# A change to a kernel

A Trainium2 kernel in Tile for eight cores. Each change is traced through the code before it is run; then its result is given, and at the end why.

## The inputs

From the reference program:

~~~python
kernel_name = 'mk_xattn_ffn_d1_seqx_r4_c1189e'
~~~

The reference program's inputs, by name, type and shape, before any split over the cores:

~~~text
x: bfloat16 [16, 112, 256]
ctx_1024: bfloat16 [16, 375, 256]
L0_xattn_Wq: bfloat16 [256, 256]
L0_xattn_bq: bfloat16 [256]
L0_xattn_Wk: bfloat16 [256, 256]
L0_xattn_bk: bfloat16 [256]
L0_xattn_Wv: bfloat16 [256, 256]
L0_xattn_bv: bfloat16 [256]
L0_ffn_w_router: bfloat16 [256, 8]
L0_ffn_w_gating: bfloat16 [256, 8]
L0_ffn_w_gate: bfloat16 [8, 256, 1024]
L0_ffn_w_up: bfloat16 [8, 256, 1024]
L0_ffn_w_down: bfloat16 [8, 1024, 256]
~~~

## The kernel

This version passes the check below.

~~~python
import math
import concourse.bass as bass
import concourse.tile as tile
from concourse import mybir
from concourse.masks import make_identity
BF = mybir.dt.bfloat16
F32 = mybir.dt.float32
ALU = mybir.AluOpType
ACT = mybir.ActivationFunctionType
AX = mybir.AxisListType
ET = mybir.EngineType
T = 112
D = 256
E = 8
F = 1024
KEYS = (128, 128, 119)
def input_shard_spec():
    all8 = ("core_a", "core_b", "hbm")
    return {
        "x": (all8, None, None),
        "ctx_1024": (all8, None, None),
    }
def kernel(tc, ins, outs):
    nc = tc.nc
    with (
        tc.sbuf_pool(name="const", bufs=1) as cp,
        tc.sbuf_pool(name="wts", bufs=1) as wp,
        tc.sbuf_pool(name="work", bufs=2) as sp,
        tc.sbuf_pool(name="stream", bufs=4) as st,
        tc.psum_pool(name="acc", bufs=1) as pacc,
        tc.psum_pool(name="pg", bufs=3) as pg,
        tc.psum_pool(name="pu", bufs=3) as pu,
    ):
        with tc.manual_schedule(engines={ET.PE, ET.DVE, ET.Activation, ET.Pool, ET.SP}):
            body(tc, nc, ins, outs, cp, wp, sp, st, pacc, pg, pu)
def body(tc, nc, ins, outs, cp, wp, sp, st, pacc, pg, pu):
    out = outs[0]
    x_d, ctx_d = ins["x"], ins["ctx_1024"]
    groups = [list(range(8))]
    x_sb = cp.tile([T, 2, D], BF, name="x_sb")
    ctx_sb = [cp.tile([128, 3, D], BF, name=f"ctx{h}") for h in range(2)]
    wq, wk, wv = (cp.tile([128, 2, D], BF, name=n) for n in ("wq", "wk", "wv"))
    bq = cp.tile([128, 2], BF, name="bq")
    bv = cp.tile([T, D], BF, name="bv")
    wr = cp.tile([128, 2, 16], BF, name="wr")
    def load_ctx(h, part, eng):
        c = ctx_sb[h]
        if part == 0:
            eng.dma_start(out=c[:, 0:2, :], in_=ctx_d[h, 0:256, :].rearrange("(p t) d -> p t d", t=2))
        else:
            eng.dma_start(out=c[0:119, 2, :], in_=ctx_d[h, 256:375, :])
    def load_w(w, n):
        nc.sync.dma_start(out=w[:], in_=ins["L0_xattn_" + n][:, :].rearrange("(k p) d -> p k d", p=128))
    ident = cp.tile([128, 128], BF, name="ident")
    make_identity(nc, ident[:])
    warm = cp.tile([128, 512], BF, name="warm")
    nc.vector.memset(warm[:], 0.0)
    mhalf = cp.tile([T, 1], F32, name="mhalf")
    nc.vector.memset(mhalf[:], -0.5)
    scr = cp.tile([T, 1], F32, name="scr")
    nc.scalar.activation(scr[:], mhalf[:], ACT.Exp)
    nc.sync.dma_start(out=x_sb[:], in_=x_d[:, :, :].rearrange("b t d -> t b d"))
    load_ctx(0, 0, nc.sync)
    load_ctx(0, 1, nc.sync)
    load_w(wk, "Wk")
    load_w(wq, "Wq")
    load_w(wv, "Wv")
    with nc.allow_non_contiguous_dma(reason="small bias"):
        nc.sync.dma_start(out=bq[:], in_=ins["L0_xattn_bq"][:].rearrange("(k p) -> p k", p=128))
    load_ctx(1, 0, nc.sync)
    load_ctx(1, 1, nc.sync)
    with nc.allow_non_contiguous_dma(reason="small bias"):
        nc.sync.dma_start(out=bv[:], in_=ins["L0_xattn_bv"][:].partition_broadcast(T))
        nc.sync.dma_start(out=wr[:, :, 0:8], in_=ins["L0_ffn_w_router"][:, :].rearrange("(k p) e -> p k e", p=128))
        nc.sync.dma_start(out=wr[:, :, 8:16], in_=ins["L0_ffn_w_gating"][:, :].rearrange("(k p) e -> p k e", p=128))
    wg_sb, wu_sb, wd_sb = [], [], []
    for e in range(E):
        wg = wp.tile([128, 2, F], BF, name=f"wg{e}")
        wu = wp.tile([128, 2, F], BF, name=f"wu{e}")
        wd = wp.tile([128, 8, D], BF, name=f"wd{e}")
        wg_sb.append(wg)
        wu_sb.append(wu)
        wd_sb.append(wd)
    def load_g(e):
        nc.sync.dma_start(out=wg_sb[e][:], in_=ins["L0_ffn_w_gate"][e].rearrange("(k p) f -> p k f", p=128))
    def load_u(e):
        nc.sync.dma_start(out=wu_sb[e][:], in_=ins["L0_ffn_w_up"][e].rearrange("(k p) f -> p k f", p=128))
    def load_d(e):
        nc.sync.dma_start(out=wd_sb[e][:], in_=ins["L0_ffn_w_down"][e].rearrange("(k p) d -> p k d", p=128))
    load_g(0)
    load_g(1)
    load_g(2)
    load_u(0)
    load_u(1)
    load_d(0)
    load_u(2)
    load_d(1)
    load_d(2)
    for e in range(3, E):
        load_g(e)
        load_u(e)
        load_d(e)
    accb = [pacc.tile([128, 512], F32, name=f"acc{h}") for h in range(2)]
    acc = [a[:, 0:2 * T].rearrange("p (a t) -> p a t", a=2) for a in accb]
    def warmup(n, cols=224):
        for _ in range(n):
            nc.tensor.matmul(accb[1][:, 0:cols], lhsT=warm[:, 0:128], rhs=warm[:, 0:cols], start=True, stop=True, skip_group_check=True)
    x1 = [cp.tile([T, D], F32, name=f"x1_{h}") for h in range(2)]
    xnT = cp.tile([128, 2, 2, T], BF, name="xnT")
    xs = cp.tile([128, E, 2, 2, T], BF, name="xs")
    S = [dict(), dict()]
    def stats(h, src, key):
        s = S[h]
        stt = sp.tile([T, 6], F32, name="bnst")
        nc.vector.bn_stats(out=stt[:], in_=src)
        mv = sp.tile([T, 2], F32, name="bnmv")
        nc.vector.bn_aggr(out=mv[:], in_=stt[:])
        ve = sp.tile([T, 1], F32, name="ve")
        nc.vector.tensor_scalar_add(ve[:], mv[:, 1:2], 1e-5)
        rstd = sp.tile([T, 1], F32, name="rstd")
        nc.gpsimd.tensor_tensor(out=rstd[:], in0=ve[:], in1=mhalf[:], op=ALU.pow)
        s[key] = (mv, rstd)
    def norm(h, src, key):
        mv, rstd = S[h][key]
        xn = sp.tile([T, D], BF, name="xn")
        nc.vector.tensor_scalar(out=xn[:], in0=src, scalar1=mv[:, 0:1], scalar2=rstd[:], op0=ALU.subtract, op1=ALU.mult)
        S[h]["xn"] = xn
    def norm_T(h):
        tp = pg.tile([128, 2, T], BF, name="g")
        for k in range(2):
            nc.tensor.transpose(tp[:, k, :], S[h]["xn"][:, k * 128:(k + 1) * 128], ident[:T, :T])
        S[h]["tp"] = tp
    def xT_copy(h):
        S[h]["xT"] = sp.tile([128, 2, T], BF, name="xT")
        nc.vector.tensor_copy(S[h]["xT"][:], S[h]["tp"][:])
    def xnT_copy(h):
        nc.vector.tensor_copy(xnT[:, :, h, :], S[h]["tp"][:])
    def xb(h):
        S[h]["xb"] = sp.tile([T, D], F32, name="xb")
        nc.gpsimd.tensor_add(S[h]["xb"][:], x_sb[:, h, :], bv[:])
    def ctxT(h):
        cT = sp.tile([128, 2, 384], BF, name="cT")
        S[h]["cT"] = cT
        S[h]["cps"] = []
        for k in range(2):
            cps = pu.tile([128, 384], BF, name="u")
            S[h]["cps"].append(cps)
            for t in range(3):
                n = KEYS[t]
                nc.tensor.transpose(cps[:, t * 128:t * 128 + n], ctx_sb[h][:n, t, k * 128:(k + 1) * 128], ident[:n, :n])
    def cT_evac(h, k, eng):
        dst, src = S[h]["cT"][:, k, 0:375], S[h]["cps"][k][:, 0:375]
        if eng == "v":
            nc.vector.tensor_copy(dst, src)
        else:
            nc.scalar.copy(dst, src)
    def kT_(h, d):
        cT = S[h]["cT"]
        if d == 0:
            S[h]["kT"] = sp.tile([128, 2, 384], BF, name="kT")
        kps = pu.tile([128, 375], F32, name="u")
        for k in range(2):
            nc.tensor.matmul(kps[:], lhsT=wk[:, k, d * 128:(d + 1) * 128], rhs=cT[:, k, 0:375], start=k == 0, stop=k == 1)
        nc.scalar.mul(S[h]["kT"][:, d, 0:375], kps[:], 1.0 / 16)
    def q_mm(h):
        q_ps = pg.tile([128, 2, T], F32, name="g")
        for c in range(2):
            for k in range(2):
                nc.tensor.matmul(q_ps[:, c, :], lhsT=wq[:, k, c * 128:(c + 1) * 128], rhs=S[h]["xT"][:, k, :], start=k == 0, stop=k == 1)
        S[h]["q_ps"] = q_ps
    def q_evac(h):
        qT = sp.tile([128, 2, T], BF, name="qT")
        nc.vector.tensor_add(qT[:], S[h]["q_ps"][:], bq[:].unsqueeze(2).to_broadcast([128, 2, T]))
        S[h]["qT"] = qT
    def scores(h):
        qT, kT = S[h]["qT"], S[h]["kT"]
        s_ps = pg.tile([T, 375], F32, name="g")
        for k in range(2):
            nc.tensor.matmul(s_ps[:], lhsT=qT[:, k, :], rhs=kT[:, k, 0:375], start=k == 0, stop=k == 1)
        S[h]["s"] = s_ps
    def rowmax(h):
        nm = sp.tile([T, 1], F32, name="nm")
        nc.vector.reduce_max(out=nm[:], in_=S[h]["s"][:], axis=AX.X, negate=True)
        S[h]["nm"] = nm
    def v_(h, part):
        cT = S[h]["cT"]
        if "v" not in S[h]:
            S[h]["v"] = sp.tile([128, 3, D], BF, name="v_sb")
        v_sb = S[h]["v"]
        if part == 0:
            v_ps = pu.tile([128, 2, D], F32, name="u")
            for t in range(2):
                for k in range(2):
                    nc.tensor.matmul(v_ps[:, t, :], lhsT=cT[:, k, t * 128:(t + 1) * 128], rhs=wv[:, k, :], start=k == 0, stop=k == 1)
            nc.scalar.copy(v_sb[:, 0:2, :], v_ps[:])
        else:
            v_ps2 = pu.tile([128, D], F32, name="u")
            for k in range(2):
                nc.tensor.matmul(v_ps2[:119, :], lhsT=cT[:, k, 256:375], rhs=wv[:, k, :], start=k == 0, stop=k == 1)
            nc.scalar.copy(v_sb[:119, 2, :], v_ps2[:119, :])
    def exps(h):
        s_ps, nm = S[h]["s"], S[h]["nm"]
        p_sb = sp.tile([T, 384], BF, name="p_sb")
        rs = sp.tile([T, 1], F32, name="rs")
        nc.scalar.activation(p_sb[:, 0:375], s_ps[:], ACT.Exp, bias=nm[:], scale=1.0, accum_out=rs[:])
        S[h]["p"], S[h]["rs"] = p_sb, rs
    def pT_(h):
        p_sb = S[h]["p"]
        pT = sp.tile([128, 3, T], BF, name="pT")
        pt_ps = pg.tile([128, 2, T], BF, name="g")
        for t in range(2):
            nc.tensor.transpose(pt_ps[:, t, :], p_sb[:, t * 128:(t + 1) * 128], ident[:T, :T])
        nc.vector.tensor_copy(pT[:, 0:2, :], pt_ps[:])
        pt2 = pg.tile([128, T], BF, name="g")
        nc.tensor.transpose(pt2[:119, :], p_sb[:, 256:375], ident[:T, :T])
        nc.scalar.copy(pT[:119, 2, :], pt2[:119, :])
        rinv = sp.tile([T, 1], F32, name="rinv")
        nc.vector.reciprocal(rinv[:], S[h]["rs"][:])
        S[h]["pT"], S[h]["rinv"] = pT, rinv
    def av(h):
        pT, v_sb = S[h]["pT"], S[h]["v"]
        o_ps = pg.tile([T, D], F32, name="g")
        for t in range(3):
            n = KEYS[t]
            nc.tensor.matmul(o_ps[:], lhsT=pT[:n, t, :], rhs=v_sb[:n, t, :], start=t == 0, stop=t == 2)
        S[h]["o"] = o_ps
    def x1_(h):
        nc.vector.scalar_tensor_tensor(out=x1[h][:], in0=S[h]["o"][:], scalar=S[h]["rinv"][:], in1=S[h]["xb"][:], op0=ALU.mult, op1=ALU.add)
    def logits(h):
        l_ps = pu.tile([T, 2, 8], F32, name="u")
        for k in range(2):
            nc.tensor.matmul(l_ps[:].rearrange("t a e -> t (a e)"), lhsT=xnT[:, k, h, :], rhs=wr[:, k, :], start=k == 0, stop=k == 1)
        S[h]["l"] = l_ps
    def r_sub(h):
        l_ps = S[h]["l"]
        mx = sp.tile([T, 2], F32, name="mx")
        nc.vector.reduce_max(out=mx[:], in_=l_ps[:], axis=AX.X)
        lm = sp.tile([T, 2, 8], F32, name="lm")
        nc.vector.tensor_scalar(out=lm[:, 0, :], in0=l_ps[:, 0, :], scalar1=mx[:, 0:1], scalar2=-1.0, op0=ALU.subtract, op1=ALU.add)
        nc.vector.tensor_scalar(out=lm[:, 1, :], in0=l_ps[:, 1, :], scalar1=mx[:, 1:2], scalar2=10.0, op0=ALU.subtract, op1=ALU.mult)
        nc.vector.tensor_scalar_add(lm[:, 1, :], lm[:, 1, :], -1.0)
        S[h]["lm"] = lm
    def r_silu(h):
        sl = sp.tile([T, 2, 8], F32, name="sl")
        nc.scalar.activation(sl[:], S[h]["lm"][:], ACT.Silu)
        S[h]["sl"] = sl
    def r_exp(h):
        lm, sl = S[h]["lm"], S[h]["sl"]
        ry = sp.tile([T, 2, 8], F32, name="ry")
        nc.vector.reciprocal(ry[:], lm[:])
        sg = sp.tile([T, 2, 8], F32, name="rsg")
        nc.vector.tensor_mul(sg[:], sl[:], ry[:])
        om = sp.tile([T, 2, 8], F32, name="om")
        nc.vector.tensor_scalar(out=om[:], in0=sg[:], scalar1=-1.0, scalar2=1.0, op0=ALU.mult, op1=ALU.add)
        nc.vector.reciprocal(om[:], om[:])
        er = sp.tile([T, 2, 8], F32, name="er")
        nc.vector.tensor_mul(er[:], sg[:], om[:])
        S[h]["er"] = er
    def r_cw(h):
        er = S[h]["er"]
        ss = sp.tile([T, 2], F32, name="ss")
        nc.vector.reduce_sum(out=ss[:], in_=er[:], axis=AX.X)
        pr = sp.tile([T, 8], F32, name="pr")
        psm = sp.tile([T, 1], F32, name="psm")
        nc.vector.scalar_tensor_tensor(out=pr[:], in0=er[:, 0, :], scalar=1.0, in1=er[:, 1, :], op0=ALU.mult, op1=ALU.mult, accum_out=psm[:])
        den = sp.tile([T, 1], F32, name="den")
        nc.vector.tensor_scalar(out=den[:], in0=ss[:, 0:1], scalar1=ss[:, 1:2], scalar2=1e-9, op0=ALU.mult, op1=ALU.mult)
        nc.vector.tensor_add(den[:], den[:], psm[:])
        rden = sp.tile([T, 1], F32, name="rden")
        nc.vector.reciprocal(rden[:], den[:])
        cw = sp.tile([T, 8], BF, name="cw")
        nc.vector.tensor_scalar_mul(cw[:], pr[:], rden[:])
        S[h]["cw"] = cw
    def r_bc(h, e0, ne, eng):
        cw = S[h]["cw"]
        cb = pu.tile([128, ne, T], F32, name="u")
        for i in range(ne):
            nc.tensor.matmul(cb[:, i, :], lhsT=cw[:, e0 + i:e0 + i + 1].to_broadcast([T, 128]), rhs=ident[:T, :T], start=True, stop=True)
        if eng == "v":
            for k in range(2):
                nc.vector.tensor_mul(xs[:, e0:e0 + ne, k, h, :], cb[:], xnT[:, k, h, :].unsqueeze(1).to_broadcast([128, ne, T]))
        else:
            cbs = sp.tile([128, ne, T], BF, name="cbs")
            nc.scalar.copy(cbs[:], cb[:])
            for k in range(2):
                nc.gpsimd.tensor_mul(xs[:, e0:e0 + ne, k, h, :], cbs[:], xnT[:, k, h, :].unsqueeze(1).to_broadcast([128, ne, T]))
    hs = {}
    sgs = {}
    def rhs_of(base, hsel):
        return base[:, hsel, :] if hsel < 2 else base.rearrange("p h t -> p (h t)")
    def gate(e, hsel, f0, tanh=False):
        w = T if hsel < 2 else 2 * T
        nf = 448 // w
        g = pg.tile([128, nf, w], F32, name="g")
        for i in range(nf):
            f = f0 + i
            for k in range(2):
                nc.tensor.matmul(g[:, i, :], lhsT=wg_sb[e][:, k, f * 128:(f + 1) * 128], rhs=rhs_of(xnT[:, k, :, :], hsel), start=k == 0, stop=k == 1)
        sg = st.tile([128, nf, w], BF, name="sg", bufs=12)
        if tanh:
            th = st.tile([128, nf, w], F32, name="th", bufs=2)
            nc.scalar.activation(th[:], g[:], ACT.Tanh, scale=0.5)
            nc.vector.scalar_tensor_tensor(out=sg[:], in0=th[:], scalar=1.0, in1=g[:], op0=ALU.add, op1=ALU.mult)
        else:
            nc.scalar.activation(sg[:], g[:], ACT.Silu)
        sgs[e, hsel, f0] = (sg, tanh)
    def up(e, hsel, f0):
        w = T if hsel < 2 else 2 * T
        nf = 448 // w
        u = pu.tile([128, nf, w], F32, name="u")
        for i in range(nf):
            f = f0 + i
            for k in range(2):
                nc.tensor.matmul(u[:, i, :], lhsT=wu_sb[e][:, k, f * 128:(f + 1) * 128], rhs=rhs_of(xs[:, e, k, :, :], hsel), start=k == 0, stop=k == 1)
        if (e, hsel) not in hs:
            hs[e, hsel] = st.tile([128, 8, w], BF, name="h", bufs=8)
        sg, tanh = sgs.pop((e, hsel, f0))
        dst = hs[e, hsel][:, f0:f0 + nf, :]
        if tanh:
            nc.vector.scalar_tensor_tensor(out=dst, in0=sg[:], scalar=0.5, in1=u[:], op0=ALU.mult, op1=ALU.mult)
        else:
            nc.vector.tensor_mul(dst, sg[:], u[:])
    started = set()
    def down(e, hsel, fs, last=False):
        for f in fs:
            for h in ((0, 1) if hsel == 2 else (hsel,)):
                src = hs[e, hsel]
                r = src[:, f, h * T:(h + 1) * T] if hsel == 2 else src[:, f, :]
                for c in range(2):
                    nc.tensor.matmul(acc[h][:, c, :], lhsT=wd_sb[e][:, f, c * 128:(c + 1) * 128], rhs=r,
                                     start=h not in started, stop=last and f == 7, skip_group_check=True)
                    started.add(h)
    mine = [cp.tile([128, D], BF, name=f"mine{h}") for h in range(2)]
    every = [cp.tile([128, 8, D], BF, name=f"every{h}") for h in range(2)]
    fin = {}
    def oT_evac(h):
        oT = sp.tile([128, 2, T], BF, name="oT")
        nc.scalar.copy(oT[:], acc[h])
        S[h]["oT"] = oT
    def fin_start(h):
        fin[h] = pu.tile([T, D], F32, name="u")
    def fin_down(e, h, fs):
        for f in fs:
            nc.tensor.matmul(fin[h][:], lhsT=hs[e, h][:, f, :], rhs=wd_sb[e][:, f, :], start=f == 0, stop=False, skip_group_check=True)
    def fin_acc(h):
        for c in range(2):
            nc.tensor.matmul(fin[h][:, c * 128:(c + 1) * 128], lhsT=S[h]["oT"][:, c, :], rhs=ident[:], start=False, stop=True, skip_group_check=True)
    def fin_out(cc, h):
        nc.vector.tensor_add(mine[h][:T, :], fin[h][:], x1[h][:])
        inc = cc.remote_dma_broadcast_einops(every[h][:], mine[h][:], remote_sem=cc.sems[h], repeat="R p f -> S p R f")
        cc.wait_inc(cc.sems[h], inc, acquire=[every[h][:]])
        nc.sync.dma_start(out=out[:, :, :].rearrange("(r b) t d -> b t r d", b=2)[h], in_=every[h][:T, :, :])
    A, B = 0, 1
    warmup(5, 448)
    stats(A, x_sb[:, A, :], "ln1")
    ctxT(A)
    cT_evac(A, 0, "s")
    cT_evac(A, 1, "v")
    stats(B, x_sb[:, B, :], "ln1")
    norm(A, x_sb[:, A, :], "ln1")
    xb(A)
    xb(B)
    warmup(1)
    kT_(A, 0)
    norm_T(A)
    xT_copy(A)
    kT_(A, 1)
    norm(B, x_sb[:, B, :], "ln1")
    q_mm(A)
    q_evac(A)
    v_(A, 0)
    norm_T(B)
    scores(A)
    ctxT(B)
    cT_evac(B, 0, "v")
    cT_evac(B, 1, "s")
    xT_copy(B)
    v_(A, 1)
    rowmax(A)
    q_mm(B)
    q_evac(B)
    exps(A)
    kT_(B, 0)
    kT_(B, 1)
    pT_(A)
    v_(B, 1)
    av(A)
    x1_(A)
    scores(B)
    v_(B, 0)
    stats(A, x1[A][:], "ln2")
    rowmax(B)
    exps(B)
    norm(A, x1[A][:], "ln2")
    warmup(10)
    norm_T(A)
    xnT_copy(A)
    logits(A)
    pT_(B)
    r_sub(A)
    gate(0, A, 0)
    r_silu(A)
    av(B)
    x1_(B)
    gate(0, A, 4)
    stats(B, x1[B][:], "ln2")
    r_exp(A)
    norm(B, x1[B][:], "ln2")
    r_cw(A)
    gate(1, A, 0)
    gate(1, A, 4)
    norm_T(B)
    xnT_copy(B)
    logits(B)
    gate(2, A, 0)
    r_bc(A, 0, 2, "v")
    r_sub(B)
    r_silu(B)
    gate(2, A, 4)
    r_exp(B)
    up(0, A, 0)
    r_cw(B)
    up(0, A, 4)
    r_bc(A, 2, 3, "s")
    gate(0, B, 0)
    up(1, A, 0)
    gate(0, B, 4)
    up(1, A, 4)
    r_bc(B, 0, 2, "v")
    down(0, A, range(8))
    gate(1, B, 0)
    up(0, B, 0)
    r_bc(A, 5, 3, "s")
    r_bc(B, 2, 3, "s")
    gate(1, B, 4)
    up(0, B, 4)
    down(1, A, range(8))
    up(2, A, 0)
    gate(2, B, 0)
    up(1, B, 0)
    down(0, B, range(8))
    r_bc(B, 5, 3, "s")
    up(2, A, 4)
    gate(2, B, 4)
    up(1, B, 4)
    for h in range(2):
        nc.gpsimd.memset(mine[h][:], 0.0)
    down(2, A, range(8))
    up(2, B, 0)
    up(2, B, 4)
    down(1, B, range(8))
    prev = (2, B)
    for e in range(3, 6):
        for c in range(4):
            gate(e, 2, 2 * c)
            up(e, 2, 2 * c)
            down(prev[0], prev[1], (2 * c, 2 * c + 1))
        prev = (e, 2)
    with tc.collective(replica_groups=groups, shared_outs=[every[0][:], every[1][:]], sems=2) as cc:
        gate(6, 0, 0)
        up(6, 0, 0)
        down(5, 2, range(0, 4))
        gate(6, 0, 4)
        up(6, 0, 4)
        down(5, 2, range(4, 8))
        gate(7, 0, 0)
        up(7, 0, 0)
        gate(7, 0, 4)
        up(7, 0, 4)
        down(6, 0, range(8), last=True)
        oT_evac(0)
        gate(6, 1, 0)
        up(6, 1, 0)
        fin_start(0)
        fin_down(7, 0, range(0, 4))
        gate(6, 1, 4)
        fin_down(7, 0, range(4, 8))
        fin_acc(0)
        fin_out(cc, 0)
        up(6, 1, 4)
        gate(7, 1, 0)
        gate(7, 1, 4)
        up(7, 1, 0)
        up(7, 1, 4)
        down(6, 1, range(8), last=True)
        oT_evac(1)
        fin_start(1)
        fin_down(7, 1, range(8))
        fin_acc(1)
        fin_out(cc, 1)
~~~

## The check

Each version is built for the chip and then run in the instruction-level simulator with its race detector on. The run must end, and the outputs must be finite and agree with the reference within bounds. A version can fail by a data race, a semaphore race, a deadlock, NaN or inf, wrong values, a read of memory that it has not written, or a refusal by the build. The simulator fills memory that was never written with NaN and refuses most reads of bytes that still belong to an earlier tile. Tile gives a tile its slot at its first write; tiles of one tag take their slots in the order in which the code first writes them, while other ready work may be reordered; a deadlock over slots is found when the kernel is built.

## Change 1, to the kernel above

~~~diff
--- before.py
+++ after.py
@@ -2,7 +2,9 @@
 import concourse.bass as bass
 import concourse.tile as tile
 from concourse import mybir
+from concourse.libnrt import PhysicalAddress
 from concourse.masks import make_identity
+from concourse.replica_groups import get_dma_mask_from_physical, logical_to_physical_core_id
 BF = mybir.dt.bfloat16
 F32 = mybir.dt.float32
 ALU = mybir.AluOpType
@@ -345,10 +347,18 @@
     def fin_acc(h):
         for c in range(2):
             nc.tensor.matmul(fin[h][:, c * 128:(c + 1) * 128], lhsT=S[h]["oT"][:, c, :], rhs=ident[:], start=False, stop=True, skip_group_check=True)
+    def send(cc, h):
+        for arm in tc.SwitchCoreId([ET.Pool], n=128):
+            rank = arm.logical % 8
+            root = PhysicalAddress.from_phys(logical_to_physical_core_id(arm.logical - rank))
+            mask = get_dma_mask_from_physical(arm.pa.phys, root.phys)
+            cc.remote_dma(every[h][:T, rank, :], mine[h][:T, :], remote_sem=cc.sems[h], pid=root.pnc, routing_id=root.rid, dma_engine_mask=mask)
+            if rank == 0:
+                inc = sum(bin(get_dma_mask_from_physical(logical_to_physical_core_id(arm.logical + r), root.phys)).count("1") for r in range(8))
+                cc.wait_inc(cc.sems[h], inc, acquire=[every[h][:]])
     def fin_out(cc, h):
         nc.vector.tensor_add(mine[h][:T, :], fin[h][:], x1[h][:])
-        inc = cc.remote_dma_broadcast_einops(every[h][:], mine[h][:], remote_sem=cc.sems[h], repeat="R p f -> S p R f")
-        cc.wait_inc(cc.sems[h], inc, acquire=[every[h][:]])
+        send(cc, h)
         nc.sync.dma_start(out=out[:, :, :].rearrange("(r b) t d -> b t r d", b=2)[h], in_=every[h][:T, :, :])
     A, B = 0, 1
     warmup(5, 448)
@@ -444,7 +454,7 @@
     gate(2, B, 4)
     up(1, B, 4)
     for h in range(2):
-        nc.gpsimd.memset(mine[h][:], 0.0)
+        nc.gpsimd.memset(every[h][:], 0.0)
     down(2, A, range(8))
     up(2, B, 0)
     up(2, B, 4)
~~~

### Trace

1. The diff, hunk by hunk.
 - Imports: `PhysicalAddress`, `get_dma_mask_from_physical` and `logical_to_physical_core_id`. No memory is touched.
 - New `send(cc, h)`: per-core arms on Pool, a `remote_dma` from `mine[h][:T, :]` to `every[h][:T, rank, :]` at `root`, and `wait_inc` on `cc.sems[h]` in arms with `rank == 0`.
 - `fin_out`: the broadcast and the unconditional wait are replaced by `send(cc, h)`. The store to `out` is kept.
 - The Pool memset moves from `mine[h][:]` to `every[h][:]`. `every[h]` is [128, 8, 256] BF, 4096 bytes per partition, and `mine[h]` is [128, 256] BF.
 - No pool tag, PSUM tile or matmul changes, and no SBUF is added.

2. The lost memset of `mine`. Is any byte of `mine` read that nobody writes? The writer is `nc.vector.tensor_add(mine[h][:T, :], fin[h][:], x1[h][:])`, which covers partitions 0 to 111 and all 256 columns. The old broadcast read `mine[h][:]`, including partitions 112 to 127, so it needed the memset. The new read is `mine[h][:T, :]`, exactly the written rows. Removing the memset leaves no unwritten read.

3. The new memset of `every`. Is it legal, and who reads the bytes? `every[h]` is SBUF in pool `const`, and a Pool memset of SBUF is legal. It covers 128 partitions and 8 x 256 elements of zero. The store reads `every[h][:T, :, :]`, so every byte it reads is at least zero on every core. NaN from unwritten memory is closed by this line.

4. Can the memset of the root land on top of data that a sender has already written? The memset is issued before `with tc.collective(... shared_outs=[every[0][:], every[1][:]], sems=2)`, and both tiles are named as shared outputs. A collective has ready signals that peers wait for, so a remote write into a shared output comes after the owner is ready, and the owner's earlier local write is a traced access to the same tile. The printed lines give the builder the means to order these two. The sends are also far later: between them stand the gates and ups of experts 6 and 7.

5. `send` by hand, on one chip with logical ids 0 to 7.
 - Id 0: `rank = 0`, `root` is the physical address of logical 0, destination `every[h][:112, 0, :]` on itself.
 - Id 3: `rank = 3`, `arm.logical - rank = 0`, destination `every[h][:112, 3, :]` on core 0.
 - Id 7: `rank = 7`, destination `every[h][:112, 7, :]` on core 0.
 - Id 127, the last arm: `rank = 7`, base 120, destination on core 120.
 The eight destinations in one root are disjoint 512-byte columns of 112 partitions each. Shapes agree: source [112, 256] and destination [112, 256]. No two senders overlap.

6. The semaphore count. The sender uses `mask = get_dma_mask_from_physical(arm.pa.phys, root.phys)`. The root sums the bit count of the same function with each sender `arm.logical + r`, r from 0 to 7, and the same `root.phys`. At the root `arm.logical` is the base, so the ids are base to base + 7, precisely the senders. If one participating engine posts one increment, the sum is the full arrival count. The Trainium skill's DMA page says that each participating engine posts a strongly ordered +1 after its data, and that only the full count means all landed. The wait is for the whole total, so early arrivals from some senders cannot satisfy it. `cc.sems[0]` serves h = 0 and `cc.sems[1]` serves h = 1, each used once per root, so increments of the two halves cannot be mixed. How `remote_dma` itself scales its increment is not printed; the sum and the mask at least match each other.

7. Does a non-root core wait for increments that never come? The wait stands under `if rank == 0:`, evaluated per arm. Arms 1 to 7 contain only the send. Their own `cc.sems[h]` receives nothing and is waited on by nothing. The root gets all eight sends, its own included, with no condition on which core sends. No cycle of waits appears.

8. The root's store. It is issued on SP after `send`, and it reads `every[h][:T, :, :]`. The wait names `acquire=[every[h][:]]`, so the store has a traced dependence on the acquiring instruction in the arm. On the root, columns 0 to 7 hold the eight ranks' rows when SP starts. `out` is viewed as `"(r b) t d -> b t r d"` with b = 2, so row 2r + h gets rank r's result for half h. The root's output is the same as before.

9. The non-root store. What does core 3 write to its `out`? The line `nc.sync.dma_start(out=out[:, :, :]..., in_=every[h][:T, :, :])` stands outside the arms, so all eight cores execute it. The writers of `every[h]` on core 3 are the memset, and remote writes aimed at core 3. All remote writes have `pid=root.pnc, routing_id=root.rid`, that is core 0. So core 3's `every[h]` remains zero and all sixteen rows of its `out` become 0.0. Even row 2*3 + h, its own result, is not there, since `mine[h]` went only to core 0.

10. Does core 3's output count? In the base kernel `remote_dma_broadcast_einops(... repeat="R p f -> S p R f")` delivers every rank's block to every core, and each core stores the complete sixteen rows. `input_shard_spec` shards only `x` and `ctx_1024`; no sharding of the output is printed, so the output stands as a full copy per core. With that contract seven of the eight copies are finite zeros. The lines that would restrict the comparison to the root are not printed, which leaves that possibility open.

11. Remaining neighbours. On Pool, the work just before the memset of `every[0]` is the `r_bc` multiplies, which touch `xs` and not `every`. Afterwards Pool has the memset of `every[1]` and, later, the sends. On DVE the add into `mine[h]` precedes the send by a traced dependence on `mine[h][:T, :]`. PSUM use of `fin[h]` is untouched. Space is unchanged.

12. Weighing. The disjoint destinations, the matching mask count and the root-only wait all close, and the root's copy looks right. The first fault met on every schedule is at the store on ranks 1 to 7: zeros where the reference has data, finite because of the memset. The forecast is wrong values, with the remaining doubt resting on whether every core's copy is compared and on the builder's handling of the arms.

Verdict before the run: it gives wrong values (chance of passing: 33 in 100).

### Result

The version passed the check.

## Why change 1 passed

A near version deadlocked:

~~~text
concourse.bass_interp.DeadlockException: Deadlock detected!
 Core 0 deadlocked waiting for Sem101 (collective_0_88), sem=96 is_ge 128 in instruction I-3616
 Core 0 deadlocked waiting for Sem97 (barrier_Pool_Activation_PE_DVE_SP_release), sem=0 is_ge 1 in instruction I-3302
~~~

From that version to this one:

~~~diff
--- before.py
+++ after.py
@@ -355,6 +355,6 @@
             cc.remote_dma(every[h][:T, rank, :], mine[h][:T, :], remote_sem=cc.sems[h], pid=root.pnc, routing_id=root.rid, dma_engine_mask=mask)
             if rank == 0:
-                inc = bin(mask).count("1")
-                cc.wait_inc(cc.sems[h], 8 * inc, acquire=[every[h][:]])
+                inc = sum(bin(get_dma_mask_from_physical(logical_to_physical_core_id(arm.logical + r), root.phys)).count("1") for r in range(8))
+                cc.wait_inc(cc.sems[h], inc, acquire=[every[h][:]])
     def fin_out(cc, h):
         nc.vector.tensor_add(mine[h][:T, :], fin[h][:], x1[h][:])
~~~

The easiest break is the root's count. Eight senders reach one core, each with `mask = get_dma_mask_from_physical(arm.pa.phys, root.phys)`, so the engines used may depend on the pair of cores. The passing line sums the bits of that same call over `r in range(8)`, the actual senders.

The near version took `inc = bin(mask).count("1")` in the root's own arm and announced `8 * inc`. Its message shows `sem=96 is_ge 128`, so the root's own mask has 16 bits, while all eight sends delivered 96, an average of 12. Single masks are not printed. The wait for 128 could never be met; the `Sem97` barrier line is likely a consequence.

The rule comes from the tools' settled behaviour: `cc.wait_inc` executes nothing by default, but later accesses of the `acquire` buffer wait for the announced total, and every announced total is waited for at the kernel's end. The total must therefore equal the arrivals.

On the other seven ranks the store reads zeros written by `nc.gpsimd.memset(every[h][:], 0.0)`, hence finite bytes. That these copies did not fail the comparison is known only from the pass.

On a chip. No chip run of this version is shown, and a pass in the simulator leaves that open.

The trace in hindsight. Step 10 went wrong at "so the output stands as a full copy per core". The zeros it derives are real, but that contract was inferred from the absence of output sharding in `input_shard_spec`, and from the old broadcast filling every core. The base kernel computing eight full copies does not show that eight are compared. In the change every send names `root.pnc`, only `rank == 0` announces a count, and `every` is zeroed for cores that receive nothing. Together these lines describe a gather onto one core, but they do not say which copies the check compares. Step 12 then ranked that inference as met "on every schedule".

Step 7 says the other cores' semaphore "is waited on by nothing". The store stands after the join, so it waits for the largest total over the arms; the join pads the arms without one, and that is why those cores do not hang. The "acquiring instruction in the arm" of step 8 executes nothing, since `cc.wait_inc` here only announces the count and the store itself waits for it.

Step 6 was right to sum per sender, though it did not ask whether the masks differ in size.

To carry over. When a broadcast becomes per-core sends with computed engine masks, add up the increments over the real sender and receiver pairs instead of multiplying one core's count. Separate "other cores hold different finite data" from "the check compares those cores" before forecasting wrong values.
